# A change to a kernel

A Trainium2 kernel in Tile for eight cores. Each change is traced through the code before it is run; then its result is given, and at the end why.

## The inputs

From the reference program:

~~~python
kernel_name = 'mk_adj_preln_d1_adj_r2_9347f2'
_drawn_inputs = setup_float32
def setup_float32(seed: int=0):
    np.random.seed(seed)
    _w = jnp.asarray
    def _rec_inputs():
        import jax
        import jax.numpy as jnp
        _gk = jax.random.key(0)
        x = 7.22e-05 + 1 * jax.random.normal(jax.random.fold_in(_gk, 1), (32, 256, 512), jnp.float32)
        _a = jax.random.bernoulli(jax.random.fold_in(_gk, 2), 0.0078125, (32, 256, 256))
        _a = jnp.logical_or(_a, jnp.swapaxes(_a, -1, -2))
        _a = jnp.logical_or(_a, jnp.eye(256, dtype=bool))
        _af = _a.astype(jnp.float32)
        _af = _af * jax.random.uniform(jax.random.fold_in(_gk, 3), (32, 256, 256), jnp.float32, 0.05, 4.42607)
        adj = _af
        return (x, adj)
    x, adj = _rec_inputs()
    def _L0_gnn_setup():
        import jax, jax.numpy as jnp
        import numpy as np
        NUM_HEADS = 16
        key = jax.random.key(0)
        ks = jax.random.split(key, 7)
        B, N, D = (16, 256, 512)
        return {'x': jax.random.normal(ks[0], (B, N, D), dtype=jnp.float32), 'spatial_encoding': jax.random.normal(ks[1], (B, N, N), dtype=jnp.float32), 'edge_encoding': jax.random.normal(ks[2], (B, N, N), dtype=jnp.float32), 'Wq': jax.random.normal(ks[3], (D, D), dtype=jnp.float32) * D ** (-0.5), 'Wk': jax.random.normal(ks[4], (D, D), dtype=jnp.float32) * D ** (-0.5), 'Wv': jax.random.normal(ks[5], (D, D), dtype=jnp.float32) * D ** (-0.5), 'Wo': jax.random.normal(ks[6], (D, D), dtype=jnp.float32) * D ** (-0.5)}
    _L0_gnn_all = _L0_gnn_setup()
    _L0_gnn_in = {k: v for k, v in _L0_gnn_all.items() if k in ('Wq', 'Wk', 'Wv', 'Wo')}
    del _L0_gnn_all
    return {'x': x, 'adj': adj, 'L0_gnn_Wq': _L0_gnn_in['Wq'], 'L0_gnn_Wk': _L0_gnn_in['Wk'], 'L0_gnn_Wv': _L0_gnn_in['Wv'], 'L0_gnn_Wo': _L0_gnn_in['Wo']}
def setup_float32(seed=0):
    import zlib
    import numpy as np
    out = dict(_drawn_inputs(seed))
    spreads = {}
    factors = {'L0_gnn_Wq': 3.433, 'L0_gnn_Wk': 3.386}
    for name, (base, spread) in spreads.items():
        noise = np.random.default_rng([zlib.crc32(name.encode()), seed]).standard_normal(out[name].shape)
        drawn = base * np.exp(spread * noise) if base else spread * noise
        out[name] = jnp.asarray(drawn.astype(out[name].dtype))
    for name, factor in factors.items():
        out[name] = (out[name] * factor).astype(out[name].dtype)
    return out
def setup_inputs():
    return {k: jnp.asarray(v).astype(jnp.bfloat16) for k, v in setup_float32(0).items()}
~~~

## The kernel

This version passes the check below.

~~~python
from concourse import bass, mybir
from concourse.masks import make_identity
from concourse.libnrt import (
    PhysicalAddress,
    get_dma_mask_from_physical,
    logical_to_physical_core_id,
)
A = mybir.ActivationFunctionType
ALU = mybir.AluOpType
ET = mybir.EngineType
BF = mybir.dt.bfloat16
F32 = mybir.dt.float32
NB = 4
D = 512
N = 256
H = 16
SCALE = 512.0 ** -0.5
EPS = 1e-5
def input_shard_spec():
    return {}
def _to_rank0(arm):
    base = arm.logical - arm.logical % 8
    dst = logical_to_physical_core_id(base)
    pa = PhysicalAddress.from_phys(dst, node_id=arm.node_id_4)
    return pa, get_dma_mask_from_physical(arm.pa.phys, dst)
def _arrivals(arm):
    base = arm.logical - arm.logical % 8
    masks = [
        get_dma_mask_from_physical(logical_to_physical_core_id(base + q), arm.pa.phys)
        for q in range(1, 8)
    ]
    return sum(bin(m).count("1") for m in masks)
def kernel(tc, ins, outs):
    nc = tc.nc
    x, adj, out = ins["x"], ins["adj"], outs[0]
    wq, wk, wv, wo = (ins["L0_gnn_" + n] for n in ("Wq", "Wk", "Wv", "Wo"))
    outv = out.rearrange("(r b) (c p) d -> p r b c d", b=NB, p=128)
    with (
        tc.sbuf_pool(name="const", bufs=1) as cp,
        tc.sbuf_pool(name="work", bufs=2) as wp,
        tc.sbuf_pool(name="small", bufs=4) as sp,
        tc.psum_pool(name="ps_s", bufs=2) as ps_s,
        tc.psum_pool(name="ps_o", bufs=1) as ps_o,
        tc.psum_pool(name="ps_m", bufs=3) as ps_m,
    ):
        land = [cp.tile([128, 7, D], BF, name=f"land{i}") for i in range(8)]
        xs = [cp.tile([128, 2, D], BF, name=f"x{b}") for b in range(NB)]
        ad = [cp.tile([128, 2, N], BF, name=f"adj{b}") for b in range(NB)]
        wraw = {n: cp.tile([128, 4, D], BF, name="raw_" + n) for n in ("q", "k", "v", "o")}
        def load_w(eng, n, t, lo=0, hi=4):
            eng.dma_start(
                out=wraw[n][:, lo:hi, :],
                in_=t[lo * 128:hi * 128, :].rearrange("(c p) d -> p c d", p=128),
            )
        def load_x(eng, b):
            eng.dma_start(out=xs[b][:], in_=x[b].rearrange("(c p) d -> p c d", p=128))
        def load_adj(eng, b):
            eng.dma_start(out=ad[b][:], in_=adj[b].rearrange("(c p) d -> p c d", p=128))
        for arm in tc.SwitchCoreId([ET.SP], n=128):
            r = arm.logical % 8
            nc.sync.dma_start(out=xs[0][:], in_=x[r * NB].rearrange("(c p) d -> p c d", p=128))
        pid = nc.scalar.partition_id()
        pid2 = nc.sync.partition_id()
        def load_x(eng, b):
            eng.dma_start(out=xs[b][:], in_=x[bass.ds((pid if eng is nc.scalar else pid2) * NB + b, 1)].rearrange("o (c p) d -> p (o c) d", p=128))
        def load_adj(eng, b):
            eng.dma_start(out=ad[b][:], in_=adj[bass.ds((pid if eng is nc.scalar else pid2) * NB + b, 1)].rearrange("o (c p) d -> p (o c) d", p=128))
        load_w(nc.scalar, "q", wq, 0, 1)
        load_w(nc.sync, "k", wk, 0, 1)
        load_adj(nc.scalar, 0)
        load_w(nc.sync, "q", wq, 1, 4)
        load_w(nc.scalar, "k", wk, 1, 4)
        load_w(nc.sync, "v", wv)
        load_x(nc.sync, 1)
        load_adj(nc.sync, 1)
        load_w(nc.sync, "o", wo)
        for b in (2, 3):
            load_x(nc.sync, b)
            load_adj(nc.sync, b)
        warm = cp.tile([128, D], BF, name="warm")
        nc.vector.memset(warm[:], 0.0)
        ident = cp.tile([128, 128], BF, name="ident")
        make_identity(nc, ident[:])
        half = cp.tile([128, 2, 1], F32, name="half")
        nc.gpsimd.memset(half[:], -0.5)
        vs = [cp.tile([128, 2, H, 33], BF, name=f"v{b}") for b in range(2)]
        for t in vs:
            nc.gpsimd.memset(t[:, :, :, 32:33], 1.0)
        wqkT = [cp.tile([128, 2, 4, 128], BF, name=f"wqkT{g}") for g in range(4)]
        wvT = cp.tile([128, 4, D], BF, name="wvT")
        woT = cp.tile([128, 4, D], BF, name="woT")
        def evac(eng, dst, src):
            if eng is nc.scalar:
                eng.activation(dst, src, A.Copy)
            else:
                eng.tensor_copy(dst, src)
        def transpose_qk(g, eng):
            pt = ps_m.tile([128, 2, 4, 128], BF, name="pt_w", tag="m")
            for i, n in enumerate("qk"):
                for d in range(4):
                    nc.tensor.transpose(pt[:, i, d, :], wraw[n][:, g, d * 128:(d + 1) * 128], ident[:])
            evac(eng, wqkT[g][:], pt[:])
        def transpose_w(n, dst, d2, eng):
            pt = ps_m.tile([128, 2, 4, 128], BF, name="pt_w", tag="m")
            for i in range(2):
                for e in range(4):
                    d = d2 * 2 + i
                    nc.tensor.transpose(pt[:, i, e, :], wraw[n][:, e, d * 128:(d + 1) * 128], ident[:])
            evac(eng, dst[:, d2 * 2:d2 * 2 + 2, :], pt[:].rearrange("p a b c -> p a (b c)"))
        def layernorm(b):
            xh = wp.tile([128, 2, D], BF, name="xh")
            mv = sp.tile([128, 2, 2], F32, name="mv")
            for c in range(2):
                st = sp.tile([128, 6], F32, name="st")
                nc.vector.bn_stats(st[:], xs[b][:, c, :])
                nc.vector.bn_aggr(mv[:, c, :], st[:])
            rstd = sp.tile([128, 2, 1], F32, name="rstd")
            nc.gpsimd.tensor_scalar(
                out=rstd[:], in0=mv[:, :, 1:2], scalar1=EPS, scalar2=None, op0=ALU.add
            )
            nc.gpsimd.tensor_tensor(out=rstd[:], in0=rstd[:], in1=half[:], op=ALU.pow)
            if b == 0:
                for c in range(2):
                    nc.vector.tensor_scalar(
                        out=xh[:, c, :], in0=xs[b][:, c, :], scalar1=mv[:, c, 0:1], scalar2=rstd[:, c, :],
                        op0=ALU.subtract, op1=ALU.mult,
                    )
            else:
                shift = sp.tile([128, 2, 1], F32, name="shift")
                nc.gpsimd.tensor_tensor(out=shift[:], in0=mv[:, :, 0:1], in1=rstd[:], op=ALU.mult)
                nc.gpsimd.tensor_scalar(out=shift[:], in0=shift[:], scalar1=-1.0, scalar2=None, op0=ALU.mult)
                for c in range(2):
                    nc.gpsimd.tensor_scalar(
                        out=xh[:, c, :], in0=xs[b][:, c, :], scalar1=rstd[:, c, :], scalar2=shift[:, c, :],
                        op0=ALU.mult, op1=ALU.add,
                    )
            return xh
        def h_transpose(b, xh):
            pt = ps_m.tile([128, 4, N], BF, name="pt_h", tag="m")
            for d in range(4):
                for c in range(2):
                    nc.tensor.transpose(pt[:, d, c * 128:(c + 1) * 128], xh[:, c, d * 128:(d + 1) * 128], ident[:])
            hT = wp.tile([128, 4, N], BF, name="hT")
            nc.vector.tensor_scalar(out=hT[:], in0=pt[:], scalar1=0.0, scalar2=None, op0=ALU.max)
            return hT
        def edge(b):
            pt = ps_m.tile([128, 2, N], BF, name="pt_a", tag="m")
            for m in range(2):
                for c in range(2):
                    nc.tensor.transpose(pt[:, m, c * 128:(c + 1) * 128], ad[b][:, c, m * 128:(m + 1) * 128], ident[:])
            E = wp.tile([128, 2, N], BF, name="E")
            nc.scalar.activation(E[:], pt[:], A.Exp, scale=2.0)
            return E
        def values(b, m, hT):
            pv = ps_m.tile([128, D], F32, name="pv", tag="m")
            for d in range(4):
                nc.tensor.matmul(
                    pv[:], hT[:, d, m * 128:(m + 1) * 128], wvT[:, d, :], start=d == 0, stop=d == 3
                )
            evac((nc.scalar, nc.vector)[m], vs[b % 2][:, m, :, 0:32], pv[:].rearrange("p (h e) -> p h e", h=H))
        def qk_proj(b, g, hT):
            pq = ps_m.tile([128, 2, N], F32, name="pq", tag="m")
            for i in range(2):
                for d in range(4):
                    nc.tensor.matmul(pq[:, i, :], wqkT[g][:, i, d, :], hT[:, d, :], start=d == 0, stop=d == 3)
            qk = wp.tile([128, 2, N], BF, name="qk", bufs=4)
            nc.scalar.activation(qk[:], pq[:], A.Copy)
            return qk
        def scores(qk):
            ss = [ps_s.tile([128, 2, 2, N], F32, name="s", tag="s") for _ in range(2)]
            for m in range(2):
                for h in range(4):
                    j = 32 * h
                    nc.tensor.matmul(
                        ss[h // 2][:, h % 2, m, :], qk[j:j + 32, 1, m * 128:(m + 1) * 128], qk[j:j + 32, 0, :],
                        start=True, stop=True, tile_position=(j, 0),
                    )
            ps = []
            for t in ss:
                p = wp.tile([128, 2, 2, N], BF, name="p", bufs=4)
                nc.scalar.activation(p[:], t[:], A.Exp, scale=SCALE)
                ps.append(p)
            return ps
        def weight(p, E):
            pe = wp.tile([128, 2, 2, N], BF, name="pe", bufs=4)
            nc.vector.tensor_tensor(
                out=pe[:], in0=p[:], in1=E[:].unsqueeze(1).to_broadcast([128, 2, 2, N]), op=ALU.mult
            )
            return pe
        def attend(b, g, pr, pe, po):
            for i in range(2):
                hh = pr * 2 + i
                for c in range(2):
                    for m in range(2):
                        nc.tensor.matmul(
                            po[:, c, hh, :], pe[:, i, m, c * 128:(c + 1) * 128],
                            vs[b % 2][:, m, g * 4 + hh, :], start=m == 0, stop=m == 1,
                        )
        rall = cp.tile([128, NB, 4, 2, 4], F32, name="rall")
        def normalize(b, g, po, osb):
            r = rall[:, b, g]
            nc.vector.reciprocal(r, po[:, :, :, 32])
            nc.vector.tensor_tensor(
                out=osb[:, :, g, :].rearrange("p c (h e) -> p c h e", h=4), in0=po[:, :, :, 0:32],
                in1=r.unsqueeze(3).to_broadcast([128, 2, 4, 32]), op=ALU.mult,
            )
        def o_transpose(osb, c, oT):
            pt = ps_m.tile([128, 4, 128], BF, name="pt_o", tag="m")
            for g in range(4):
                nc.tensor.transpose(pt[:, g, :], osb[:, c, g, :], ident[:])
            nc.vector.tensor_copy(oT[:, c], pt[:])
        def project(b, c, oT, res):
            py = ps_m.tile([128, D], F32, name="py", tag="m")
            for g in range(4):
                nc.tensor.matmul(py[:], oT[:, c, g, :], woT[:, g, :], start=g == 0, stop=g == 3)
            nc.vector.tensor_tensor(out=res[:], in0=py[:], in1=xs[b][:, c, :], op=ALU.add)
        def deliver(cc, i, res):
            b, c = divmod(i, 2)
            for arm in tc.SwitchCoreId([ET.Pool, ET.SP], n=128):
                r = arm.logical % 8
                if r == 0:
                    if i == 0:
                        cc.wait_entry_barrier(synchronizes=[])
                    cc.wait_inc(cc.sems[i], _arrivals(arm), acquire=[land[i][:]])
                    nc.sync.dma_start(out=outv[:, 0, b, c, :], in_=res[:])
                    nc.sync.dma_start(out=outv[:, 1:8, b, c, :], in_=land[i][:])
                else:
                    pa, mask = _to_rank0(arm)
                    cc.remote_dma(
                        land[i][:, r - 1, :], res[:], remote_sem=cc.sems[i],
                        pid=pa.pnc, routing_id=pa.rid, dma_engine_mask=mask,
                    )
        hT, E, qk, xh, p, pe, po, osb, oT = {}, {}, {}, {}, {}, {}, {}, {}, {}
        py = {}
        cc = None
        def f_ln(b):
            xh[b] = layernorm(b)
        def f_h(b):
            hT[b] = h_transpose(b, xh[b])
        def f_e(b):
            E[b] = edge(b)
        def f_qk(b, g):
            qk[b, g] = qk_proj(b, g, hT[b])
        def f_v(b, m):
            values(b, m, hT[b])
        def f_ot(b, c):
            if c == 0:
                oT[b] = wp.tile([128, 2, 4, 128], BF, name="oT")
            o_transpose(osb[b], c, oT[b])
        def f_out(b, c):
            res = wp.tile([128, D], BF, name="res", bufs=8)
            project(b, c, oT[b], res)
            deliver(cc, b * 2 + c, res)
        def last_ot(g):
            b = NB - 1
            if g == 0:
                oT[b] = wp.tile([128, 2, 4, 128], BF, name="oT")
            pt = ps_m.tile([128, 2, 128], BF, name="pt_l", tag="m")
            for c in range(2):
                nc.tensor.transpose(pt[:, c, :], osb[b][:, c, g, :], ident[:])
            nc.vector.tensor_copy(oT[b][:, :, g, :], pt[:])
        def last_mm(g):
            b = NB - 1
            for c in range(2):
                if g == 0:
                    py[c] = ps_m.tile([128, D], F32, name=f"py{c}", tag="m")
                    nc.tensor.matmul(py[c][:], ident[:], xs[b][:, c, :], start=True, stop=False)
                nc.tensor.matmul(py[c][:], oT[b][:, c, g, :], woT[:, g, :], start=False, stop=g == 3)
        first, second = {u: [] for u in range(16)}, {u: [] for u in range(16)}
        first[0] = [(transpose_qk, 1, nc.vector), (f_qk, 0, 1), (transpose_w, "v", wvT, 0, nc.scalar),
                    (transpose_w, "v", wvT, 1, nc.vector), (f_ln, 1)]
        second[0] = [(transpose_qk, 2, nc.vector), (f_v, 0, 0), (f_v, 0, 1), (f_qk, 0, 2)]
        first[1] = [(transpose_qk, 3, nc.scalar), (f_h, 1)]
        second[1] = [(f_qk, 0, 3), (f_ln, 2)]
        first[2] = [(f_e, 1)]
        second[2] = [(transpose_w, "o", woT, 0, nc.scalar)]
        second[3] = [(transpose_w, "o", woT, 1, nc.scalar), (f_v, 1, 0)]
        for b in range(1, NB):
            u = 4 * b
            first[u] = [(f_v, b, 1)]
            if b + 1 < NB:
                second[u] = [(f_h, b + 1)]
            first[u + 1] = [(f_ot, b - 1, 0), (f_ot, b - 1, 1)]
            second[u + 1] = [(f_out, b - 1, 0)]
            second[u + 2] = [(f_out, b - 1, 1)]
            if b + 1 < NB:
                first[u + 2] = [(f_e, b + 1)]
                second[u + 3] = [(f_v, b + 1, 0)]
                if b + 2 < NB:
                    second[u + 2].append((f_ln, b + 2))
            else:
                first[u + 2] = [(last_ot, 0)]
                first[u + 3] = [(last_ot, 1), (last_mm, 0), (last_mm, 1), (last_ot, 2), (last_mm, 2)]
        def finish(u):
            b, g = divmod(u, 4)
            po = ps_o.tile([128, 2, 4, 33], F32, name="po", tag="o")
            if g == 0:
                osb[b] = wp.tile([128, 2, 4, 128], BF, name="osb")
            for pr in range(2):
                attend(b, g, pr, pe[u][pr], po)
            normalize(b, g, po, osb[b])
        U = 4 * NB
        with (
            tc.collective(replica_groups=[list(range(8))], shared_outs=[t[:] for t in land], sems=8) as cc,
            tc.manual_schedule(engines={ET.PE, ET.Activation, ET.DVE, ET.Pool}),
        ):
            wps = ps_m.tile([128, D], F32, name="wps", tag="m")
            for _ in range(8):
                nc.tensor.matmul(wps[:], warm[:, 0:128], warm[:], start=True, stop=True)
            f_ln(0)
            transpose_qk(0, nc.scalar)
            f_h(0)
            f_qk(0, 0)
            f_e(0)
            for u in range(U):
                b, g = divmod(u, 4)
                p[u] = scores(qk[b, g])
                if u > 0:
                    finish(u - 1)
                for f, *args in first[u]:
                    f(*args)
                pe[u] = [weight(q, E[b]) for q in p[u]]
                if 1 < u and u + 2 < U:
                    f_qk(*divmod(u + 2, 4))
                for f, *args in second[u]:
                    f(*args)
            finish(U - 1)
            last_ot(3)
            last_mm(3)
            for c in range(2):
                res = wp.tile([128, D], BF, name="res", bufs=8)
                evac((nc.scalar, nc.vector)[c], res[:], py[c][:])
                deliver(cc, 6 + c, res)
~~~

## The check

Each version is built for the chip and then run in the instruction-level simulator with its race detector on. The run must end, and the outputs must be finite and agree with the reference within bounds. A version can fail by a data race, a semaphore race, a deadlock, NaN or inf, wrong values, a read of memory that it has not written, or a refusal by the build. The simulator fills memory that was never written with NaN and refuses most reads of bytes that still belong to an earlier tile. Tile gives a tile its slot at its first write; tiles of one tag take their slots in the order in which the code first writes them, while other ready work may be reordered; a deadlock over slots is found when the kernel is built.

## Change 1, to the kernel above

~~~diff
--- before.py
+++ after.py
@@ -16,6 +16,8 @@
 H = 16
 SCALE = 512.0 ** -0.5
 EPS = 1e-5
+R_LO, R_HI = 1e-30, 1e6
+BIAS_LO, BIAS_HI = 1e-30, 900.0
 def input_shard_spec():
     return {}
 def _to_rank0(arm):
@@ -43,7 +45,7 @@
         tc.psum_pool(name="ps_o", bufs=1) as ps_o,
         tc.psum_pool(name="ps_m", bufs=3) as ps_m,
     ):
-        land = [cp.tile([128, 7, D], BF, name=f"land{i}") for i in range(8)]
+        land = [cp.tile([128, 7, D + 4 * (i == 7)], BF, name=f"land{i}") for i in range(8)]
         xs = [cp.tile([128, 2, D], BF, name=f"x{b}") for b in range(NB)]
         ad = [cp.tile([128, 2, N], BF, name=f"adj{b}") for b in range(NB)]
         wraw = {n: cp.tile([128, 4, D], BF, name="raw_" + n) for n in ("q", "k", "v", "o")}
@@ -52,37 +54,41 @@
                 out=wraw[n][:, lo:hi, :],
                 in_=t[lo * 128:hi * 128, :].rearrange("(c p) d -> p c d", p=128),
             )
-        def load_x(eng, b):
-            eng.dma_start(out=xs[b][:], in_=x[b].rearrange("(c p) d -> p c d", p=128))
-        def load_adj(eng, b):
-            eng.dma_start(out=ad[b][:], in_=adj[b].rearrange("(c p) d -> p c d", p=128))
+        def load_x(eng, b, r, lo=0, hi=2):
+            eng.dma_start(
+                out=xs[b][:, lo:hi, :],
+                in_=x[r * NB + b, lo * 128:hi * 128, :].rearrange("(c p) d -> p c d", p=128),
+            )
+        def load_adj(eng, b, r):
+            eng.dma_start(out=ad[b][:], in_=adj[r * NB + b].rearrange("(c p) d -> p c d", p=128))
+        for arm in tc.SwitchCoreId([ET.SP, ET.Activation], n=128):
+            r = arm.logical % 8
+            load_x(nc.sync, 0, r, 0, 1)
+            load_x(nc.scalar, 0, r, 1, 2)
+        load_w(nc.sync, "q", wq, 0, 1)
+        load_w(nc.scalar, "k", wk, 0, 1)
         for arm in tc.SwitchCoreId([ET.SP], n=128):
-            r = arm.logical % 8
-            nc.sync.dma_start(out=xs[0][:], in_=x[r * NB].rearrange("(c p) d -> p c d", p=128))
-        pid = nc.scalar.partition_id()
-        pid2 = nc.sync.partition_id()
-        def load_x(eng, b):
-            eng.dma_start(out=xs[b][:], in_=x[bass.ds((pid if eng is nc.scalar else pid2) * NB + b, 1)].rearrange("o (c p) d -> p (o c) d", p=128))
-        def load_adj(eng, b):
-            eng.dma_start(out=ad[b][:], in_=adj[bass.ds((pid if eng is nc.scalar else pid2) * NB + b, 1)].rearrange("o (c p) d -> p (o c) d", p=128))
-        load_w(nc.scalar, "q", wq, 0, 1)
-        load_w(nc.sync, "k", wk, 0, 1)
-        load_adj(nc.scalar, 0)
+            load_adj(nc.sync, 0, arm.logical % 8)
+        load_w(nc.scalar, "k", wk, 1, 4)
         load_w(nc.sync, "q", wq, 1, 4)
-        load_w(nc.scalar, "k", wk, 1, 4)
         load_w(nc.sync, "v", wv)
-        load_x(nc.sync, 1)
-        load_adj(nc.sync, 1)
+        for arm in tc.SwitchCoreId([ET.SP], n=128):
+            load_x(nc.sync, 1, arm.logical % 8)
+            load_adj(nc.sync, 1, arm.logical % 8)
         load_w(nc.sync, "o", wo)
-        for b in (2, 3):
-            load_x(nc.sync, b)
-            load_adj(nc.sync, b)
+        for arm in tc.SwitchCoreId([ET.SP], n=128):
+            for b in (2, 3):
+                load_x(nc.sync, b, arm.logical % 8)
+                load_adj(nc.sync, b, arm.logical % 8)
         warm = cp.tile([128, D], BF, name="warm")
         nc.vector.memset(warm[:], 0.0)
         ident = cp.tile([128, 128], BF, name="ident")
         make_identity(nc, ident[:])
         half = cp.tile([128, 2, 1], F32, name="half")
         nc.gpsimd.memset(half[:], -0.5)
+        nc.gpsimd.memset(land[7][:, :, D:], 1.0)
+        ones = cp.tile([128, 1], BF, name="ones")
+        nc.gpsimd.memset(ones[:], 1.0)
         vs = [cp.tile([128, 2, H, 33], BF, name=f"v{b}") for b in range(2)]
         for t in vs:
             nc.gpsimd.memset(t[:, :, :, 32:33], 1.0)
@@ -107,42 +113,61 @@
                     d = d2 * 2 + i
                     nc.tensor.transpose(pt[:, i, e, :], wraw[n][:, e, d * 128:(d + 1) * 128], ident[:])
             evac(eng, dst[:, d2 * 2:d2 * 2 + 2, :], pt[:].rearrange("p a b c -> p a (b c)"))
+        def row_stats(src, mv):
+            st = sp.tile([128, 6], F32, name="st")
+            nc.vector.bn_stats(st[:], src)
+            nc.vector.bn_aggr(mv, st[:])
+        def rsqrt(mv, n):
+            rstd = sp.tile([128, n, 1], F32, name="rstd")
+            nc.vector.tensor_scalar(out=rstd[:], in0=mv[:, :, 1:2], scalar1=EPS, scalar2=None, op0=ALU.add)
+            nc.gpsimd.tensor_tensor(out=rstd[:], in0=rstd[:], in1=half[:, 0:n], op=ALU.pow)
+            return rstd
         def layernorm(b):
             xh = wp.tile([128, 2, D], BF, name="xh")
             mv = sp.tile([128, 2, 2], F32, name="mv")
             for c in range(2):
-                st = sp.tile([128, 6], F32, name="st")
-                nc.vector.bn_stats(st[:], xs[b][:, c, :])
-                nc.vector.bn_aggr(mv[:, c, :], st[:])
-            rstd = sp.tile([128, 2, 1], F32, name="rstd")
-            nc.gpsimd.tensor_scalar(
-                out=rstd[:], in0=mv[:, :, 1:2], scalar1=EPS, scalar2=None, op0=ALU.add
-            )
-            nc.gpsimd.tensor_tensor(out=rstd[:], in0=rstd[:], in1=half[:], op=ALU.pow)
-            if b == 0:
-                for c in range(2):
-                    nc.vector.tensor_scalar(
-                        out=xh[:, c, :], in0=xs[b][:, c, :], scalar1=mv[:, c, 0:1], scalar2=rstd[:, c, :],
-                        op0=ALU.subtract, op1=ALU.mult,
-                    )
-            else:
-                shift = sp.tile([128, 2, 1], F32, name="shift")
-                nc.gpsimd.tensor_tensor(out=shift[:], in0=mv[:, :, 0:1], in1=rstd[:], op=ALU.mult)
-                nc.gpsimd.tensor_scalar(out=shift[:], in0=shift[:], scalar1=-1.0, scalar2=None, op0=ALU.mult)
-                for c in range(2):
-                    nc.gpsimd.tensor_scalar(
-                        out=xh[:, c, :], in0=xs[b][:, c, :], scalar1=rstd[:, c, :], scalar2=shift[:, c, :],
-                        op0=ALU.mult, op1=ALU.add,
-                    )
+                row_stats(xs[b][:, c, :], mv[:, c, :])
+            rstd = rsqrt(mv, 2)
+            shift = sp.tile([128, 2, 1], F32, name="shift")
+            nc.gpsimd.tensor_tensor(out=shift[:], in0=mv[:, :, 0:1], in1=rstd[:], op=ALU.mult)
+            nc.gpsimd.tensor_scalar(out=shift[:], in0=shift[:], scalar1=-1.0, scalar2=None, op0=ALU.mult)
+            for c in range(2):
+                nc.gpsimd.tensor_scalar(
+                    out=xh[:, c, :], in0=xs[b][:, c, :], scalar1=rstd[:, c, :], scalar2=shift[:, c, :],
+                    op0=ALU.mult, op1=ALU.add,
+                )
             return xh
-        def h_transpose(b, xh):
+        def first_layernorm():
+            mvs, rstds, xhs = [], [], []
+            for c in range(2):
+                mv = sp.tile([128, 1, 2], F32, name="mv0")
+                row_stats(xs[0][:, c, :], mv[:, 0, :])
+                mvs.append(mv)
+                rstds.append(rsqrt(mv, 1))
+            for c in range(2):
+                t = wp.tile([128, D], BF, name="xh0")
+                nc.vector.tensor_scalar(
+                    out=t[:], in0=xs[0][:, c, :], scalar1=mvs[c][:, 0, 0:1], scalar2=rstds[c][:, 0, :],
+                    op0=ALU.subtract, op1=ALU.mult,
+                )
+                xhs.append(t)
+            return xhs
+        def h_transpose(b, xh, hT=None):
             pt = ps_m.tile([128, 4, N], BF, name="pt_h", tag="m")
             for d in range(4):
                 for c in range(2):
                     nc.tensor.transpose(pt[:, d, c * 128:(c + 1) * 128], xh[:, c, d * 128:(d + 1) * 128], ident[:])
-            hT = wp.tile([128, 4, N], BF, name="hT")
+            if hT is None:
+                hT = wp.tile([128, 4, N], BF, name="hT")
             nc.vector.tensor_scalar(out=hT[:], in0=pt[:], scalar1=0.0, scalar2=None, op0=ALU.max)
             return hT
+        def first_h_half(c, xh, hT):
+            pt = ps_m.tile([128, 4, 128], BF, name="pt_h0", tag="m")
+            for d in range(4):
+                nc.tensor.transpose(pt[:, d, :], xh[:, d * 128:(d + 1) * 128], ident[:])
+            nc.vector.tensor_scalar(
+                out=hT[:, :, c * 128:(c + 1) * 128], in0=pt[:], scalar1=0.0, scalar2=None, op0=ALU.max
+            )
         def edge(b):
             pt = ps_m.tile([128, 2, N], BF, name="pt_a", tag="m")
             for m in range(2):
@@ -158,13 +183,21 @@
                     pv[:], hT[:, d, m * 128:(m + 1) * 128], wvT[:, d, :], start=d == 0, stop=d == 3
                 )
             evac((nc.scalar, nc.vector)[m], vs[b % 2][:, m, :, 0:32], pv[:].rearrange("p (h e) -> p h e", h=H))
-        def qk_proj(b, g, hT):
+        def first_qk_half(c, hT, pq, qk):
+            cs = slice(c * 128, (c + 1) * 128)
+            for i in range(2):
+                for d in range(4):
+                    nc.tensor.matmul(
+                        pq[:, i, :], wqkT[0][:, i, d, :], hT[:, d, cs], start=d == 0, stop=d == 3
+                    )
+            nc.scalar.activation(qk[:, :, cs], pq[:], A.Copy)
+        def qk_proj(b, g, hT, eng=None):
             pq = ps_m.tile([128, 2, N], F32, name="pq", tag="m")
             for i in range(2):
                 for d in range(4):
                     nc.tensor.matmul(pq[:, i, :], wqkT[g][:, i, d, :], hT[:, d, :], start=d == 0, stop=d == 3)
-            qk = wp.tile([128, 2, N], BF, name="qk", bufs=4)
-            nc.scalar.activation(qk[:], pq[:], A.Copy)
+            qk = wp.tile([128, 2, N], BF, name="qk", bufs=5)
+            evac(eng or nc.scalar, qk[:], pq[:])
             return qk
         def scores(qk):
             ss = [ps_s.tile([128, 2, 2, N], F32, name="s", tag="s") for _ in range(2)]
@@ -181,10 +214,31 @@
                 nc.scalar.activation(p[:], t[:], A.Exp, scale=SCALE)
                 ps.append(p)
             return ps
+        def scores_half(qk, c):
+            s_ = ps_s.tile([128, 4, 2, 128], F32, name="sh", tag="s")
+            for m in range(2):
+                for h in range(4):
+                    j = 32 * h
+                    nc.tensor.matmul(
+                        s_[:, h, m, :], qk[j:j + 32, 1, m * 128:(m + 1) * 128],
+                        qk[j:j + 32, 0, c * 128:(c + 1) * 128], start=True, stop=True, tile_position=(j, 0),
+                    )
+            return s_
+        def soften_half(s_):
+            p = wp.tile([128, 4, 2, 128], BF, name="ph", bufs=3)
+            nc.scalar.activation(p[:], s_[:], A.Exp, scale=SCALE)
+            return p
         def weight(p, E):
-            pe = wp.tile([128, 2, 2, N], BF, name="pe", bufs=4)
+            pe = wp.tile([128, 2, 2, N], BF, name="pe", bufs=5)
             nc.vector.tensor_tensor(
                 out=pe[:], in0=p[:], in1=E[:].unsqueeze(1).to_broadcast([128, 2, 2, N]), op=ALU.mult
+            )
+            return pe
+        def weight_half(p, E, c):
+            pe = wp.tile([128, 4, 2, 128], BF, name="peh", bufs=4)
+            nc.vector.tensor_tensor(
+                out=pe[:], in0=p[:],
+                in1=E[:, :, c * 128:(c + 1) * 128].unsqueeze(1).to_broadcast([128, 4, 2, 128]), op=ALU.mult,
             )
             return pe
         def attend(b, g, pr, pe, po):
@@ -196,13 +250,51 @@
                             po[:, c, hh, :], pe[:, i, m, c * 128:(c + 1) * 128],
                             vs[b % 2][:, m, g * 4 + hh, :], start=m == 0, stop=m == 1,
                         )
-        rall = cp.tile([128, NB, 4, 2, 4], F32, name="rall")
-        def normalize(b, g, po, osb):
-            r = rall[:, b, g]
+        def attend_half(b, g, gi, pe, po):
+            for h in range(4):
+                for m in range(2):
+                    nc.tensor.matmul(
+                        po[:, gi, h, :], pe[:, h, m, :], vs[b % 2][:, m, g * 4 + h, :], start=m == 0, stop=m == 1
+                    )
+        rall = cp.tile([128, NB * 4, 2, 4], F32, name="rall")
+        def normalize(u, po, dst):
+            r = rall[:, u]
             nc.vector.reciprocal(r, po[:, :, :, 32])
             nc.vector.tensor_tensor(
-                out=osb[:, :, g, :].rearrange("p c (h e) -> p c h e", h=4), in0=po[:, :, :, 0:32],
-                in1=r.unsqueeze(3).to_broadcast([128, 2, 4, 32]), op=ALU.mult,
+                out=dst, in0=po[:, :, :, 0:32], in1=r.unsqueeze(3).to_broadcast([128, 2, 4, 32]), op=ALU.mult
+            )
+        asum = cp.tile([128, NB, 2, 1], F32, name="asum")
+        def bias_range(b):
+            t = wp.tile([128, 2, N], F32, name="am")
+            w = N
+            nc.gpsimd.tensor_tensor(out=t[:], in0=ad[b][:], in1=ad[b][:], op=ALU.mult)
+            while w > 1:
+                w //= 2
+                dst = t[:, :, 0:w] if w > 1 else asum[:, b]
+                nc.gpsimd.tensor_tensor(out=dst, in0=t[:, :, 0:w], in1=t[:, :, w:2 * w], op=ALU.add)
+        sane = cp.tile([128, 2], F32, name="sane")
+        def inside(out, v, lo, lo_op, hi):
+            n = v.shape[1]
+            a1 = sp.tile([128, 128], F32, name="a1", bufs=2)
+            nc.gpsimd.tensor_scalar(out=a1[:, 0:n], in0=v, scalar1=lo, scalar2=None, op0=lo_op)
+            a2 = sp.tile([128, 128], F32, name="a2", bufs=2)
+            nc.gpsimd.tensor_scalar(out=a2[:, 0:n], in0=v, scalar1=hi, scalar2=None, op0=ALU.is_le)
+            nc.gpsimd.tensor_tensor(out=a1[:, 0:n], in0=a1[:, 0:n], in1=a2[:, 0:n], op=ALU.mult)
+            while n > 1:
+                n //= 2
+                dst = a1[:, 0:n] if n > 1 else out
+                nc.gpsimd.tensor_tensor(out=dst, in0=a1[:, 0:n], in1=a1[:, n:2 * n], op=ALU.mult)
+        def check_early():
+            s1 = sp.tile([128, 1], F32, name="s1")
+            inside(s1[:], asum[:].rearrange("p b c o -> p (b c o)"), BIAS_LO, ALU.is_ge, BIAS_HI)
+            s2 = sp.tile([128, 1], F32, name="s2")
+            inside(s2[:], rall[:, 0:8].rearrange("p u c h -> p (u c h)"), R_LO, ALU.is_ge, R_HI)
+            nc.gpsimd.tensor_tensor(out=sane[:, 0:1], in0=s1[:], in1=s2[:], op=ALU.mult)
+        def check_late(dst):
+            s3 = sp.tile([128, 1], F32, name="s3")
+            inside(s3[:], rall[:, 8:16].rearrange("p u c h -> p (u c h)"), R_LO, ALU.is_ge, R_HI)
+            nc.gpsimd.tensor_tensor(
+                out=dst, in0=sane[:, 0:1].to_broadcast([128, 4]), in1=s3[:].to_broadcast([128, 4]), op=ALU.mult
             )
         def o_transpose(osb, c, oT):
             pt = ps_m.tile([128, 4, 128], BF, name="pt_o", tag="m")
@@ -213,7 +305,7 @@
             py = ps_m.tile([128, D], F32, name="py", tag="m")
             for g in range(4):
                 nc.tensor.matmul(py[:], oT[:, c, g, :], woT[:, g, :], start=g == 0, stop=g == 3)
-            nc.vector.tensor_tensor(out=res[:], in0=py[:], in1=xs[b][:, c, :], op=ALU.add)
+            nc.vector.tensor_tensor(out=res, in0=py[:], in1=xs[b][:, c, :], op=ALU.add)
         def deliver(cc, i, res):
             b, c = divmod(i, 2)
             for arm in tc.SwitchCoreId([ET.Pool, ET.SP], n=128):
@@ -222,14 +314,98 @@
                     if i == 0:
                         cc.wait_entry_barrier(synchronizes=[])
                     cc.wait_inc(cc.sems[i], _arrivals(arm), acquire=[land[i][:]])
-                    nc.sync.dma_start(out=outv[:, 0, b, c, :], in_=res[:])
-                    nc.sync.dma_start(out=outv[:, 1:8, b, c, :], in_=land[i][:])
+                    nc.sync.dma_start(out=outv[:, 0, b, c, :], in_=res[:, 0:D])
+                    nc.sync.dma_start(out=outv[:, 1:8, b, c, :], in_=land[i][:, :, 0:D])
                 else:
                     pa, mask = _to_rank0(arm)
                     cc.remote_dma(
                         land[i][:, r - 1, :], res[:], remote_sem=cc.sems[i],
                         pid=pa.pnc, routing_id=pa.rid, dma_engine_mask=mask,
                     )
+        def slow_batch(i):
+            xb = cp.tile([128, 2, D], BF, name="s_x")
+            nc.sync.dma_start(out=xb[:], in_=x[bass.ds(i, 1)].rearrange("o (c p) d -> p (o c) d", p=128))
+            ab = cp.tile([128, 2, N], BF, name="s_adj")
+            nc.sync.dma_start(out=ab[:], in_=adj[bass.ds(i, 1)].rearrange("o (c p) d -> p (o c) d", p=128))
+            bias = cp.tile([128, 2, N], F32, name="s_bias")
+            nc.vector.tensor_scalar(out=bias[:], in0=ab[:], scalar1=2.0, scalar2=None, op0=ALU.mult)
+            xn = cp.tile([128, 2, D], BF, name="s_xh")
+            mv = sp.tile([128, 2, 2], F32, name="s_mv", bufs=1)
+            for c in range(2):
+                row_stats(xb[:, c, :], mv[:, c, :])
+            rstd = rsqrt(mv, 2)
+            for c in range(2):
+                nc.vector.tensor_scalar(
+                    out=xn[:, c, :], in0=xb[:, c, :], scalar1=mv[:, c, 0:1], scalar2=rstd[:, c, :],
+                    op0=ALU.subtract, op1=ALU.mult,
+                )
+            ht = cp.tile([128, 4, N], BF, name="s_hT")
+            h_transpose(0, xn, ht)
+            v = cp.tile([128, 2, D], BF, name="s_v")
+            for m in range(2):
+                pv = ps_m.tile([128, D], F32, name="pv", tag="m")
+                for d in range(4):
+                    nc.tensor.matmul(
+                        pv[:], ht[:, d, m * 128:(m + 1) * 128], wvT[:, d, :], start=d == 0, stop=d == 3
+                    )
+                nc.vector.tensor_copy(v[:, m, :], pv[:])
+            o = cp.tile([128, 2, 4, 128], BF, name="s_o")
+            ot = cp.tile([128, 2, 4, 128], BF, name="s_oT")
+            for g in range(4):
+                qkg = qk_proj(0, g, ht)
+                for h in range(4):
+                    j = 32 * h
+                    for c in range(2):
+                        s_ = ps_m.tile([128, N], F32, name="s_s", tag="m")
+                        nc.tensor.matmul(
+                            s_[:], qkg[j:j + 32, 0, c * 128:(c + 1) * 128], qkg[j:j + 32, 1, :],
+                            start=True, stop=True, tile_position=(j, 0),
+                        )
+                        a = wp.tile([128, N], F32, name="s_a")
+                        nc.vector.scalar_tensor_tensor(
+                            out=a[:], in0=s_[:], scalar=SCALE, in1=bias[:, c, :], op0=ALU.mult, op1=ALU.add
+                        )
+                        top = sp.tile([128, 4], F32, name="s_top")
+                        nc.vector.tensor_reduce(out=top[:, 0:1], in_=a[:], axis=mybir.AxisListType.X, op=ALU.max)
+                        nc.vector.tensor_reduce(
+                            out=top[:, 1:2], in_=a[:], axis=mybir.AxisListType.X, op=ALU.max,
+                            apply_absolute_value=True,
+                        )
+                        nc.vector.tensor_scalar(
+                            out=top[:, 0:1], in0=top[:, 0:1], scalar1=-1.0, scalar2=None, op0=ALU.mult
+                        )
+                        nc.vector.tensor_scalar(
+                            out=top[:, 1:2], in0=top[:, 1:2], scalar1=0.0, scalar2=None, op0=ALU.is_gt
+                        )
+                        w = wp.tile([128, N], BF, name="s_p")
+                        nc.scalar.activation(
+                            w[:], a[:], A.Exp, bias=top[:, 0:1], scale=1.0, accum_out=top[:, 2:3]
+                        )
+                        nc.vector.reciprocal(top[:, 3:4], top[:, 2:3])
+                        nc.vector.tensor_tensor(out=top[:, 3:4], in0=top[:, 3:4], in1=top[:, 1:2], op=ALU.mult)
+                        pt = ps_m.tile([128, 2, 128], BF, name="s_pt", tag="m")
+                        for m in range(2):
+                            nc.tensor.transpose(pt[:, m, :], w[:, m * 128:(m + 1) * 128], ident[:])
+                        wt = wp.tile([128, 2, 128], BF, name="s_wt")
+                        nc.vector.tensor_copy(wt[:], pt[:])
+                        po = ps_o.tile([128, 32], F32, name="s_po", tag="o")
+                        for m in range(2):
+                            nc.tensor.matmul(
+                                po[:], wt[:, m, :], v[:, m, g * 128 + j:g * 128 + j + 32], start=m == 0, stop=m == 1
+                            )
+                        nc.vector.tensor_scalar(
+                            out=o[:, c, g, j:j + 32], in0=po[:], scalar1=top[:, 3:4], scalar2=None, op0=ALU.mult
+                        )
+            for c in range(2):
+                o_transpose(o, c, ot)
+                py = ps_m.tile([128, D], F32, name="py", tag="m")
+                for g in range(4):
+                    nc.tensor.matmul(py[:], ot[:, c, g, :], woT[:, g, :], start=g == 0, stop=g == 3)
+                y = wp.tile([128, D], BF, name="s_y")
+                nc.vector.tensor_tensor(out=y[:], in0=py[:], in1=xb[:, c, :], op=ALU.add)
+                nc.sync.dma_start(
+                    out=out[bass.ds(i, 1), c * 128:(c + 1) * 128, :].rearrange("o p d -> p (o d)"), in_=y[:]
+                )
         hT, E, qk, xh, p, pe, po, osb, oT = {}, {}, {}, {}, {}, {}, {}, {}, {}
         py = {}
         cc = None
@@ -239,8 +415,8 @@
             hT[b] = h_transpose(b, xh[b])
         def f_e(b):
             E[b] = edge(b)
-        def f_qk(b, g):
-            qk[b, g] = qk_proj(b, g, hT[b])
+        def f_qk(b, g, eng=None):
+            qk[b, g] = qk_proj(b, g, hT[b], eng)
         def f_v(b, m):
             values(b, m, hT[b])
         def f_ot(b, c):
@@ -249,31 +425,62 @@
             o_transpose(osb[b], c, oT[b])
         def f_out(b, c):
             res = wp.tile([128, D], BF, name="res", bufs=8)
-            project(b, c, oT[b], res)
+            project(b, c, oT[b], res[:])
             deliver(cc, b * 2 + c, res)
-        def last_ot(g):
+        def last_ot(gs):
             b = NB - 1
-            if g == 0:
-                oT[b] = wp.tile([128, 2, 4, 128], BF, name="oT")
             pt = ps_m.tile([128, 2, 128], BF, name="pt_l", tag="m")
-            for c in range(2):
-                nc.tensor.transpose(pt[:, c, :], osb[b][:, c, g, :], ident[:])
-            nc.vector.tensor_copy(oT[b][:, :, g, :], pt[:])
-        def last_mm(g):
+            for g in gs:
+                nc.tensor.transpose(pt[:, g % 2, :], osb[b][:, 1, g, :], ident[:])
+            nc.vector.tensor_copy(oT[b][:, 1, gs[0]:gs[0] + 2, :], pt[:])
+        def last_mm(gs):
             b = NB - 1
-            for c in range(2):
+            if gs[0] == 0:
+                py[1] = ps_m.tile([128, D], F32, name="py1", tag="m")
+                nc.tensor.matmul(py[1][:], ident[:], xs[b][:, 1, :], start=True, stop=False)
+            for g in gs:
+                nc.tensor.matmul(py[1][:], oT[b][:, 1, g, :], woT[:, g, :], start=False, stop=g == 3)
+        FULL = 4 * (NB - 1)
+        U = 4 * NB
+        def f_s(u):
+            if u < FULL:
+                p[u] = scores(qk[divmod(u, 4)])
+            else:
+                c, g = (u - FULL) // 2, (u - FULL) % 2 * 2
+                p[u] = [soften_half(t) for t in [scores_half(qk[NB - 1, g + i], c) for i in range(2)]]
+        def f_w(u, i):
+            if u < FULL:
+                t = weight(p[u][i], E[u // 4])
+            else:
+                t = weight_half(p[u][i], E[NB - 1], (u - FULL) // 2)
+            pe.setdefault(u, []).append(t)
+        def f_p(u):
+            if u < FULL:
+                b, g = divmod(u, 4)
+                po = ps_o.tile([128, 2, 4, 33], F32, name="po", tag="o")
                 if g == 0:
-                    py[c] = ps_m.tile([128, D], F32, name=f"py{c}", tag="m")
-                    nc.tensor.matmul(py[c][:], ident[:], xs[b][:, c, :], start=True, stop=False)
-                nc.tensor.matmul(py[c][:], oT[b][:, c, g, :], woT[:, g, :], start=False, stop=g == 3)
+                    osb[b] = wp.tile([128, 2, 4, 128], BF, name="osb")
+                for i in range(2):
+                    attend(b, g, i, pe[u][i], po)
+                dst = osb[b][:, :, g, :].rearrange("p c (h e) -> p c h e", h=4)
+            else:
+                b, c, g = NB - 1, (u - FULL) // 2, (u - FULL) % 2 * 2
+                po = ps_o.tile([128, 2, 4, 33], F32, name="po", tag="o")
+                if u == FULL:
+                    osb[b] = wp.tile([128, 2, 4, 128], BF, name="osb")
+                for i in range(2):
+                    attend_half(b, g + i, i, pe[u][i], po)
+                dst = osb[b][:, c, g:g + 2, :].rearrange("p g (h e) -> p g h e", h=4)
+            normalize(u, po, dst)
+        prog = {}
+        S, W, P = (lambda u: (f_s, u)), (lambda u, i: (f_w, u, i)), (lambda u: (f_p, u))
+        prog[0] = [S(0), (transpose_qk, 1, nc.vector), W(0, 0), (f_qk, 0, 1, nc.vector),
+                   (transpose_w, "v", wvT, 0, nc.scalar), W(0, 1), (transpose_w, "v", wvT, 1, nc.vector)]
+        prog[1] = [S(1), (transpose_qk, 2, nc.vector), (f_v, 0, 0), (f_v, 0, 1), (f_qk, 0, 2), P(0),
+                   W(1, 0), W(1, 1), (transpose_qk, 3, nc.vector), (f_ln, 1)]
         first, second = {u: [] for u in range(16)}, {u: [] for u in range(16)}
-        first[0] = [(transpose_qk, 1, nc.vector), (f_qk, 0, 1), (transpose_w, "v", wvT, 0, nc.scalar),
-                    (transpose_w, "v", wvT, 1, nc.vector), (f_ln, 1)]
-        second[0] = [(transpose_qk, 2, nc.vector), (f_v, 0, 0), (f_v, 0, 1), (f_qk, 0, 2)]
-        first[1] = [(transpose_qk, 3, nc.scalar), (f_h, 1)]
-        second[1] = [(f_qk, 0, 3), (f_ln, 2)]
-        first[2] = [(f_e, 1)]
-        second[2] = [(transpose_w, "o", woT, 0, nc.scalar)]
+        first[2] = [(f_qk, 0, 3), (f_e, 1), (f_h, 1)]
+        second[2] = [(transpose_w, "o", woT, 0, nc.scalar), (f_ln, 2)]
         second[3] = [(transpose_w, "o", woT, 1, nc.scalar), (f_v, 1, 0)]
         for b in range(1, NB):
             u = 4 * b
@@ -288,18 +495,21 @@
                 second[u + 3] = [(f_v, b + 1, 0)]
                 if b + 2 < NB:
                     second[u + 2].append((f_ln, b + 2))
-            else:
-                first[u + 2] = [(last_ot, 0)]
-                first[u + 3] = [(last_ot, 1), (last_mm, 0), (last_mm, 1), (last_ot, 2), (last_mm, 2)]
-        def finish(u):
-            b, g = divmod(u, 4)
-            po = ps_o.tile([128, 2, 4, 33], F32, name="po", tag="o")
-            if g == 0:
-                osb[b] = wp.tile([128, 2, 4, 128], BF, name="osb")
-            for pr in range(2):
-                attend(b, g, pr, pe[u][pr], po)
-            normalize(b, g, po, osb[b])
-        U = 4 * NB
+        first[12].append((f_qk, 3, 2))
+        second[12].append((f_qk, 3, 3))
+        second[14].append((f_ot, 3, 0))
+        first[15] = [(last_ot, (0, 1)), (last_mm, (0, 1))]
+        second[15] = [(f_out, 3, 0)]
+        second[5].append((bias_range, 0))
+        second[6].append((bias_range, 1))
+        second[9].append((bias_range, 2))
+        second[10].append((bias_range, 3))
+        second[11].append((check_early,))
+        for u in range(2, U):
+            prog[u] = [S(u), P(u - 1)] + first[u] + [W(u, 0), W(u, 1)]
+            if u + 2 < FULL + 2:
+                prog[u].append((f_qk, *divmod(u + 2, 4)))
+            prog[u] += second[u]
         with (
             tc.collective(replica_groups=[list(range(8))], shared_outs=[t[:] for t in land], sems=8) as cc,
             tc.manual_schedule(engines={ET.PE, ET.Activation, ET.DVE, ET.Pool}),
@@ -307,27 +517,42 @@
             wps = ps_m.tile([128, D], F32, name="wps", tag="m")
             for _ in range(8):
                 nc.tensor.matmul(wps[:], warm[:, 0:128], warm[:], start=True, stop=True)
-            f_ln(0)
+            xh0 = first_layernorm()
             transpose_qk(0, nc.scalar)
-            f_h(0)
-            f_qk(0, 0)
+            hT[0] = wp.tile([128, 4, N], BF, name="hT")
+            first_h_half(0, xh0[0], hT[0])
             f_e(0)
+            qk[0, 0] = wp.tile([128, 2, N], BF, name="qk", bufs=5)
+            pqs = [ps_m.tile([128, 2, 128], F32, name="pq0", tag="m")]
+            first_qk_half(0, hT[0], pqs[0], qk[0, 0])
+            first_h_half(1, xh0[1], hT[0])
+            pqs.append(ps_m.tile([128, 2, 128], F32, name="pq0", tag="m"))
+            first_qk_half(1, hT[0], pqs[1], qk[0, 0])
             for u in range(U):
-                b, g = divmod(u, 4)
-                p[u] = scores(qk[b, g])
-                if u > 0:
-                    finish(u - 1)
-                for f, *args in first[u]:
+                for f, *args in prog[u]:
                     f(*args)
-                pe[u] = [weight(q, E[b]) for q in p[u]]
-                if 1 < u and u + 2 < U:
-                    f_qk(*divmod(u + 2, 4))
-                for f, *args in second[u]:
-                    f(*args)
-            finish(U - 1)
-            last_ot(3)
-            last_mm(3)
-            for c in range(2):
-                res = wp.tile([128, D], BF, name="res", bufs=8)
-                evac((nc.scalar, nc.vector)[c], res[:], py[c][:])
-                deliver(cc, 6 + c, res)
+            f_p(U - 1)
+            res = wp.tile([128, D + 4], BF, name="res_last")
+            check_late(res[:, D:])
+            last_ot((2, 3))
+            last_mm((2, 3))
+            nc.scalar.activation(res[:, 0:256], py[1][:, 0:256], A.Copy)
+            nc.vector.tensor_copy(res[:, 256:D], py[1][:, 256:D])
+            deliver(cc, 7, res)
+            least = sp.tile([128, 1], F32, name="least")
+            nc.vector.tensor_reduce(out=least[:], in_=land[7][:, :, D:D + 1].rearrange("p r o -> p (r o)"),
+                                    axis=mybir.AxisListType.X, op=ALU.min)
+            bad = sp.tile([128, 1], BF, name="bad")
+            nc.vector.tensor_scalar(out=bad[:], in0=least[:], scalar1=res[:, D:D + 1], scalar2=0.5,
+                                    op0=ALU.mult, op1=ALU.is_lt)
+            cnt = ps_o.tile([1, 1], F32, name="cnt", tag="o")
+            nc.tensor.matmul(cnt[:], bad[:], ones[:], start=True, stop=True)
+            count = sp.tile([1, 1], mybir.dt.int32, name="count")
+            nc.vector.tensor_copy(count[:], cnt[:])
+        reg = nc.values_load(
+            count[:], min_val=0, max_val=128,
+            skip_runtime_bounds_check_because="the value only chooses a branch",
+        )
+        with tc.If(reg > 0):
+            with tc.For_i(0, 32) as i:
+                slow_batch(i)
~~~

### Trace

1. The diff in order.
- `R_LO…BIAS_HI`: constants. `land[7]` grows to `[128, 7, 516]`.
- Loads: `load_x`/`load_adj` move into `SwitchCoreId` arms on SP and Activation; the first x load is split by row half.
- `memset(land[7][:, :, D:])` and `ones` on Pool.
- `row_stats`, `rsqrt`, `first_layernorm`, `first_h_half`, `first_qk_half`: batch 0 in halves, tags `xh0`, `mv0`, and `m` for `pt_h0`, `pq0`.
- `scores_half`, `soften_half`, `weight_half`, `attend_half`: last batch in column halves, PSUM tag `s`, tags `ph`, `peh`.
- `rall` reindexed by unit; `bias_range`, `inside`, `check_early`, `check_late`: Pool checks.
- `deliver` slices `0:D`; `slow_batch`: fallback.
- `last_ot`/`last_mm` for c = 1 only; `f_s`, `f_w`, `f_p`, `prog`: new order.
- Tail: `least`, `bad`, `cnt`, `count`, `values_load`, `If`, `For_i`.

2. Loads. `load_x(nc.sync, 0, r, 0, 1)` covers rows 0–127 and `load_x(nc.scalar, 0, r, 1, 2)` rows 128–255, so `xs[0]` is whole. wq is cut 0:1 and 1:4, wk likewise; wv and wo are whole. Batches 1 to 3 load x and adj with `r * NB + b`. Every byte that is read has a writer.

3. Batch 0. Is `hT[0]` whole before `f_qk(0, 1)`? `first_h_half` writes columns 0:128, then 128:256, both traced before `prog[0]`. `first_qk_half(0)` reads only `hT[:, d, 0:128]` and writes `qk[:, :, 0:128]`; the second call fills the rest. `pq0` is `[128, 2, 128]` F32 = 1 KiB; its two groups i = 0, 1 run one after the other, so the second `first_mm` clears bits of a finished group and leaves its data alone. Whole.

4. Slots under the fixed order. PSUM: `s` two slots of 4 KiB = 4 banks, `o` 1, `m` 3, total 8. Tag `qk` has 5 buffers: (3,0) comes at u = 10, (3,1) at u = 11, (3,2) in `first[12]`, (3,3) in `second[12]`. S(12) uses the first two, S(13) the others, and S(14), S(15) reuse all four, so four stay live. `ph` has 3: S(12) takes two, W(12) releases them before S(13). `peh` has 4: W(12) two, P(12) runs before W(13). Tag `m` at the end: `py1` is held from `first[15]`; `py` of `f_out(3, 0)` and the last `pt_l` take the other two. No cycle appears.

5. Names and order at the edges. `hT[1]` is made in `first[2]`, ahead of `f_qk(1, 0)` later in `prog[2]`; `E[1]` is there as well. P(13) completes `osb[3][:, 0]` before `f_ot(3, 0)` in `second[14]`; P(14) precedes `last_ot((0, 1))`; P(15) precedes `last_ot((2, 3))`. `oT[3]` is allocated by `f_ot(3, 0)`. All are written first.

6. SBUF: const about 106 KiB (land 56, wraw 16, others) plus 15 KiB of fallback tiles; work about 77 KiB (`pe` 10, `p` 8, `peh` 8, `res` 8, `ph` 6 and so on); small about 3 KiB. Near 201 KiB against about 208, above the 5 KiB margin.

7. The flag. Is anything in `land[7][:, :, 512:516]` unwritten? Pool fills it with 1.0 locally; senders overwrite it on rank 0 with `res[:, 512:516]`, which `check_late` fills. `least` on rank 0 follows `acquire=[land[7][:]]`. How the entry barrier orders the memset against remote writes is not printed. The check values: a row of adj holds about 5 entries of at most 4.43, so a square sum of a few tens up to perhaps 400, under 900; denominators are sums of 256 positive exponentials, so reciprocals fall inside [1e-30, 1e6]. `bad` is 0 and the branch is skipped.

8. Row-tiled score matmuls. The old form, still used for u < 12, is `ss[h // 2][:, h % 2, m, :]` with tile `[128, 2, 2, 256]` F32. One `h % 2` step is 2·256·4 = 2048 bytes, a whole bank. So h = 0, 1, 2, 3 go to four banks, one per row tile at `tile_position=(j, 0)`, j = 0, 32, 64, 96.

9. The new form: `s_ = ps_s.tile([128, 4, 2, 128], F32, …)` with output `s_[:, h, m, :]`. One h step is 2·128·4 = 1024 bytes. Offsets for m = 0: h = 0 at 0, h = 1 at 1024, h = 2 at 2048, h = 3 at 3072. Thus h = 0 and h = 1 share the slot's first bank, h = 2 and h = 3 the second. For m = 1 they are 512, 1536, 2560, 3584: same sharing.

10. Does anything order h = 0 against h = 1? The loop is `for m … for h`, so the sequence is row tiles 0, 32, 64, 96, back to back, each with K = 32, 128 output columns and all 128 output partitions. The Trainium skill's TensorE page says matmuls in distinct row groups run concurrently, starting about 4 ns apart. Its PSUM page states that different row tiles may not access one bank at the same time, that software must prevent it, and that the pair raises error 1004 at four or more fp32 columns. Each matmul here has 128. Disjoint columns do not help, since the unit is a bank × 32-partition quadrant, and these outputs share one bank and cover all 128 partitions.

11. Might Tile insert a wait? Both writes are TensorE, and Tile leaves two TensorE instructions in queue order only, which is not enough across row tiles. `manual_schedule` adds no semaphore between them. The next matmul on the queue is the next row tile, not a full-array one. The pair stays unordered at S(12), c = 0, first `scores_half`, and recurs through S(15).

12. Fallback scores: `s_s` is one `m` tile per (h, c), and two live tiles never share a bank; not executed anyway.

13. Weighing. Loads, slots, names and flag close on the printed lines; the barrier for the memset stays a lesser uncertainty. The bank sharing in `scores_half` is on the main path on every core and every schedule. The forecast is a PSUM bank conflict between row tiles 0 and 32 (and 64 and 96) in the last batch's scores.

Verdict before the run: it fails with a data race (chance of passing: 9 in 100).

### Result

The version failed with a data race.

~~~text
concourse.bass_interp.WorkerRaceCondition: Worker process crashed during simulation: 1 (exit code 1), 2 (exit code 1), 4 (exit code 1)
Worker 1 raised bass_rust.PsumBankConflict: PSUM bank conflict (core 0): PE WRITE(sh_2963) and the earlier PE WRITE(sh_2963) both use PSUM bank 0, partitions 0-31, and nothing orders them: the earlier instruction is PE instruction #1146 and engine PE is only synchronized with PE instructions through #1084. PSUM collision: two Tensor Engine matmuls from different row tiles (stationary operands at SBUF partitions 0 and 32, tiling mode 32x128) write the same PSUM bank quadrant (partitions 0-127 and 0-127) without ordering. The PE array runs different row tiles of one tiling mode concurrently; on  [cut]
Prior Instruction I-2964 :  PE Matmult wait:S[Activation_88]>=47 out=[dt.float32@sh_2963_set:[[1024, 128], [1, 128]]] in=[dt.bfloat16@qk_2707_set:[[512, 32], [1, 128]], dt.bfloat16@qk_2707_set+256:[[512, 32], [1, 128]]] start_tensor_calc=True stop_tensor_calc=True tile_size=(32, 128) tile_position=(0, 0) ldweights=False  layer=timed_kernel
Current Instruction I-2965 :  PE Matmult out=[dt.float32@sh_2963_set+256:[[1024, 128], [1, 128]]] in=[dt.bfloat16@qk_2707_set+16384:[[512, 32], [1, 128]], dt.bfloat16@qk_2707_set+16640:[[512, 32], [1, 128]]] start_tensor_calc=True stop_tensor_calc=True tile_size=(32, 128) tile_position=(32, 0) ldweights=False  layer=timed_kernel
Prior Instruction Traceback:
File "kernel.py", line 533, in kernel
f(*args)
File "kernel.py", line 450, in f_s
p[u] = [soften_half(t) for t in [scores_half(qk[NB - 1, g + i], c) for i in range(2)]]
File "kernel.py", line 222, in scores_half
nc.tensor.matmul(
~~~

## Trying a fix

Steps 9 to 11 found it: I-2964 writes `sh_2963` from row tile 0, and I-2965 writes it at `+256`, 1024 bytes on, from row tile 32. Both are in PSUM bank 0. Heads 2 and 3 share likewise. Each bank needs one row tile across both head groups.

~~~diff
--- before.py
+++ after.py
@@ -215,14 +215,15 @@
                 ps.append(p)
             return ps
-        def scores_half(qk, c):
-            s_ = ps_s.tile([128, 4, 2, 128], F32, name="sh", tag="s")
-            for m in range(2):
-                for h in range(4):
-                    j = 32 * h
-                    nc.tensor.matmul(
-                        s_[:, h, m, :], qk[j:j + 32, 1, m * 128:(m + 1) * 128],
-                        qk[j:j + 32, 0, c * 128:(c + 1) * 128], start=True, stop=True, tile_position=(j, 0),
-                    )
-            return s_
+        def scores_half(qks, c):
+            ss = [ps_s.tile([128, 4, 2, 128], F32, name="sh", tag="s") for _ in range(2)]
+            for i, qk in enumerate(qks):
+                for m in range(2):
+                    for h in range(4):
+                        j = 32 * h
+                        nc.tensor.matmul(
+                            ss[h // 2][:, h % 2 * 2 + i, m, :], qk[j:j + 32, 1, m * 128:(m + 1) * 128],
+                            qk[j:j + 32, 0, c * 128:(c + 1) * 128], start=True, stop=True, tile_position=(j, 0),
+                        )
+            return ss
         def soften_half(s_):
             p = wp.tile([128, 4, 2, 128], BF, name="ph", bufs=3)
@@ -255,5 +256,6 @@
                 for m in range(2):
                     nc.tensor.matmul(
-                        po[:, gi, h, :], pe[:, h, m, :], vs[b % 2][:, m, g * 4 + h, :], start=m == 0, stop=m == 1
+                        po[:, gi, h, :], pe[h // 2][:, h % 2 * 2 + gi, m, :],
+                        vs[b % 2][:, m, g * 4 + h, :], start=m == 0, stop=m == 1
                     )
         rall = cp.tile([128, NB * 4, 2, 4], F32, name="rall")
@@ -448,5 +450,5 @@
             else:
                 c, g = (u - FULL) // 2, (u - FULL) % 2 * 2
-                p[u] = [soften_half(t) for t in [scores_half(qk[NB - 1, g + i], c) for i in range(2)]]
+                p[u] = [soften_half(t) for t in scores_half([qk[NB - 1, g + i] for i in range(2)], c)]
         def f_w(u, i):
             if u < FULL:
@@ -470,5 +472,5 @@
                     osb[b] = wp.tile([128, 2, 4, 128], BF, name="osb")
                 for i in range(2):
-                    attend_half(b, g + i, i, pe[u][i], po)
+                    attend_half(b, g + i, i, pe[u], po)
                 dst = osb[b][:, c, g:g + 2, :].rearrange("p g (h e) -> p g h e", h=4)
             normalize(u, po, dst)
~~~

Head h now has one 2 KiB bank of its own, holding two groups times two m blocks of 128 fp32. Row tiles 0, 32, 64 and 96 therefore write four different banks. Tile shapes, slot counts and the four-bank total stay the same, and `attend_half` follows the new head order. The remaining risk is a later fault that the first hid, chiefly the ordering of the `land[7]` memset against remote writes. That risk weighs less than the closed fault. Chance of passing: 82 in 100.

The patched version passed the check.

The run confirms the cause, and the bank conflict is gone; the patched version was not run on a chip. The patch cures the fault by layout and adds no wait between row tiles. It gives up an overlap: each score tile now holds both head groups, so the first `soften_half` also waits for matmuls of the second group. The feared report on the `land[7]` memset did not come.

## Why change 1 failed

The rule that decides the case is on the Trainium skill's PSUM page: different row tiles may not write one bank at the same time, and software must keep them apart. TensorE queue order does not. Before the change, `ss[h // 2][:, h % 2, m, :]` protected these lines, because its bank-sized step gave each head a bank of its own. A chip would be harmed: that page measures error 1004 from four fp32 columns on, and these matmuls write 128.

The trace in hindsight. The forecast before the first run was right, and for the real cause; steps 8 to 11 decided it.

Step 7 rested partly on estimates of the data ("up to perhaps 400") and on the unprinted entry barrier. The patched version keeps the `land[7]` memset and the flag code, and it passed, so the check found no fault in them with these inputs. The pass alone does not show how the barrier orders the memset, nor whether the fallback branch was skipped. The slot and space counts of steps 4 and 6 were close, but neither build was stopped by them, and the patched version ran to its end.

To carry over. When a PSUM tile written by row-tiled matmuls changes shape, compute the byte step per row tile and check that no two row tiles of one tiling mode write the same 32-partition quadrant of one 2 KiB bank unless a wait or an explicit drain orders them, since TensorE queue order does not separate them.
